# Conditioned layer-norm attention block with an expert-routed feed-forward layer

A Trainium2 kernel in raw Bass, and a series of changes to it. Each change is traced through the code, then its result is given.

The kernel works through batches in software-pipelined slots: the vector and scalar engines normalize and modulate, the tensor engine transposes, projects, scores and mixes, GPSIMD takes powers and scatters rows, and the sync queue loads. Each token's second normalized row, residual row, gate and probability go into a payload buffer, which is scattered to DRAM by expert. A second loop reads tiles of sorted rows, runs the expert's two matmuls with a GELU between, and writes the rows back by token number. Eight PSUM banks (`scores`, `flipped`, `mixed`, `side`, two each) are reused throughout. Each engine has its own instruction stream, and explicit semaphore counts by batch, block or tile order them.

## The inputs

The reference program's inputs, by name, type and shape:

~~~text
L0_attn_inputs: float32 [16, 512, 128]
L0_attn_Wq: float32 [128, 128]
L0_attn_bq: float32 [128]
L0_ffn_Wr: float32 [128, 8]
L0_ffn_br: float32 [8]
L0_ffn_W1: float32 [8, 128, 512]
L0_ffn_W2: float32 [8, 512, 128]
L0_c: float32 [16, 128]
L0_wmod: float32 [128, 768]
~~~

## The kernel

This version passes the check below. Parts that the changes do not touch are left out, as marked.

~~~python
from collections import namedtuple
from contextlib import ExitStack
import concourse.bass as bass
from concourse import mybir
P = 128
F32 = mybir.dt.float32
F32R = mybir.dt.float32r
BF16 = mybir.dt.bfloat16
I32 = mybir.dt.int32
ALU = mybir.AluOpType
ACT = mybir.ActivationFunctionType
AX_X = mybir.AxisListType.X
EPS = 1e-5
PAYLOADS = 5
X_TILES = 6
Batch = namedtuple("Batch", "n p h q r x xr")
def batch_at(n):
    return Batch(n, n % 2, n // 2, n % PAYLOADS, n // PAYLOADS, n % X_TILES, n // X_TILES)
def adaln_block(nc, x_in, Wq, bq, Wr, br, W1, W2, c_in, wmod, out):
    B, S, H = x_in.shape
    E, _, F = W1.shape
    J = S // P
    KF = F // P
    N = B * S
    ROOT = float(H) ** -0.25
    ROW = 3 * H + 4
    ROW_X1, ROW_GATE, ROW_ID, ROW_PROB = H, 2 * H, 3 * H, 3 * H + 1
    TOK = 2 * P
    REGION = N + TOK
    FULL, HALVES = N // TOK, E - 1
    TILES = FULL + HALVES
    RING = 6
    EARLY = 2 * RING
    EARLY_AFTER = B - 6
    assert (EARLY_AFTER * S - E * (TOK - 1) + TOK - 1) // TOK >= EARLY
    REST = FULL - EARLY
    SEGS = 3 * E
    NO_TAIL = (N - E * (TOK - 1) + TOK - 1) // TOK
    assert EARLY + E <= NO_TAIL <= FULL
    assert H == P and J == 4 and F == 512
    rows_dram = nc.dram_tensor("sorted_rows", [E * REGION + TOK, ROW], F32).ap()
    gates_dram = nc.dram_tensor("stored_gates", [B, 2 * H], F32).ap()
    x_view = x_in.rearrange("b (p j) h -> b p (j h)", j=J)
    out_rows = out.rearrange("b s h -> (b s) h")
    with ExitStack() as ctx:
        def sb(name, shape, dt=F32):
            return ctx.enter_context(nc.sbuf_tensor(name, shape, dt))
        def sem(name):
            return ctx.enter_context(nc.semaphore(name))
        scores = [ctx.enter_context(nc.psum_tensor(f"scores{n}", [P, 512], F32)) for n in range(2)]
        flipped = [ctx.enter_context(nc.psum_tensor(f"flipped{n}", [P, 512], F32)) for n in range(2)]
        mixed = [ctx.enter_context(nc.psum_tensor(f"mixed{n}", [P, 512], F32)) for n in range(2)]
        side = [ctx.enter_context(nc.psum_tensor(f"side{n}", [P, 512], F32)) for n in range(2)]
        ident = sb("ident", [P, P])
        upper = sb("upper", [P, P], BF16)
        ones = sb("ones", [P, P], BF16)
        neg_half = sb("neg_half", [P, J])
        region_i = sb("region_i", [P, E + 1], I32)
        region = sb("region", [P, E + 1])
        order_i = sb("order_i", [P, E], I32)
        order = sb("order", [P, E])
        token_id = sb("token_id", [P, B * J], I32)
        tile_i = sb("tile_i", [1, TILES], I32)
        tile_no = sb("tile_no", [1, TILES])
        pad_rows = sb("pad_rows", [P, ROW])
        wq_sb = sb("wq_sb", [P, H])
        bq_sb = sb("bq_sb", [P, 1])
        bq_root = sb("bq_root", [P, 1])
        wr_sb = sb("wr_sb", [P, E])
        br_sb = sb("br_sb", [P, E])
        w1_parts = sb("w1_parts", [P, E, 2, F], F32R)
        up_slot = sb("up_slot", [P, 2, 2, F], F32R)
        down_slot = sb("down_slot", [P, 3, KF, H])
        w2_sb = sb("w2_sb", [P, E * F])
        cond = sb("cond", [B, H])
        cond_e = sb("cond_e", [B, H])
        cond_d = sb("cond_d", [B, H])
        cond_s = sb("cond_s", [B, H])
        silu = sb("silu", [B, H])
        silu_t = sb("silu_t", [P, B])
        wmod_sb = sb("wmod_sb", [P, 6 * H])
        shift1 = sb("shift1", [P, B])
        scale1 = sb("scale1", [P, B])
        shift2 = sb("shift2", [P, B])
        scale2 = sb("scale2", [P, B])
# ... lines 86 to 182 left out
        s_pool = sem("s_pool")
        cond_loaded = sem("cond_loaded")
        s_small = sem("s_small")
        s_small2 = sem("s_small2")
        s_dve0 = sem("s_dve0")
        s_cond_e = sem("s_cond_e")
        s_silu = sem("s_silu")
        s_silu_tp = sem("s_silu_tp")
        s_silu_t = sem("s_silu_t")
        s_cols = sem("s_cols")
        s_rowsp = sem("s_rowsp")
        s_mod = sem("s_mod")
        s_mod_dram = sem("s_mod_dram")
        s_pad0 = sem("s_pad0")
# ... lines 197 to 203 left out
        ln1_stats = sem("ln1_stats")
        ln1_moments = sem("ln1_moments")
        var1_ready = sem("var1_ready")
        rstd1_ready = sem("rstd1_ready")
        offset1_ready = sem("offset1_ready")
        xn_ready = sem("xn_ready")
        xn_flipped = sem("xn_flipped")
        h_ready = sem("h_ready")
        q_projected = sem("q_projected")
        q_ready = sem("q_ready")
        q_hi_ready = sem("q_hi_ready")
        q_split = sem("q_split")
        v_flipped = sem("v_flipped")
# ... lines 217 to 227 left out
        ln2_moments = sem("ln2_moments")
        var2_ready = sem("var2_ready")
        rstd2_ready = sem("rstd2_ready")
        xn2_ready = sem("xn2_ready")
        xn2_flipped = sem("xn2_flipped")
        h2t_ready = sem("h2t_ready")
        logits_ready = sem("logits_ready")
        logit_ready = sem("logit_ready")
        logit_e_ready = sem("logit_e_ready")
        route_link = sem("route_link")
        probability_ready = sem("probability_ready")
        mask_ready = sem("mask_ready")
        places_ready = sem("places_ready")
        place_link = sem("place_link")
        slots_ready = sem("slots_ready")
        seen_ready = sem("seen_ready")
        ids_ready = sem("ids_ready")
        h2_flipped = sem("h2_flipped")
        h2_ready = sem("h2_ready")
        scattered = [sem(f"scattered{n}") for n in range(PAYLOADS)]
        counts_ready = sem("counts_ready")
        early_counted = sem("early_counted")
        early_link = sem("early_link")
        early_ready = sem("early_ready")
# ... lines 252 to 269 left out
        def wait(eng, s, value):
            if value > 0:
                eng.wait_ge(s, value)
        def real(b):
            return 0 <= b.n < B
        def attention_slots(slot):
            for k in range(-2, B):
                slot(k)
        def ffn_slots(slot, first):
            for k in range(first, TILES + 1):
                slot(k)
        def real_tile(t):
            return 0 <= t < TILES
        HALF_TILES = range(TILES - 2 * HALVES + 1, TILES, 2)
        def parts(t):
            return 1 if t in HALF_TILES else 2
        def halves_till(t):
            return sum(n < t for n in HALF_TILES)
        def scattered_till(t):
            return sum(16 * parts(n) for n in range(t % RING, t, RING))
        W1_SPLITS = {k: range(k * E // 2, (k + 1) * E // 2) for k in range(2)}
        block = ctx.enter_context(nc.Block())
        @block.sync
        def _(sp):
            def row(b):
                return slice(b.n, b.n + 1)
            def load_x(b):
                if not real(b):
                    return
                wait(sp, x1_ready, J * (b.n - X_TILES + 1))
                sp.dma_start(x_tile[:, b.x:b.x + 1, :, :].rearrange("p b j h -> p b (j h)"),
                             x_view[row(b)].rearrange("b p f -> p b f")
                             ).then_inc(x_loaded[b.x], 16)
            def load_gate1(b):
                if not real(b):
                    return
                wait(sp, v_ready, b.n - 1)
                sp.dma_start(gate1[:, b.p:b.p + 1, :], gates_dram[row(b), 0:H].unsqueeze(0).to_broadcast([P, 1, H])
                             ).then_inc(gate1_loaded[b.p], 16)
            def load_gate2(b):
                if not real(b):
                    return
                wait(sp, scattered[b.q], 16 * J * b.r)
                sp.dma_start(payload[:, b.q, :, ROW_GATE:ROW_GATE + H],
                             gates_dram[row(b), H:2 * H].unsqueeze(1).to_broadcast([P, J, H])
                             ).then_inc(gate2_loaded[b.q], 16)
            sp.dma_start(cond[:], c_in).then_inc(cond_loaded, 16)
            sp.dma_start(wmod_sb[:], wmod).then_inc(s_small2, 16)
            for n in range(2):
                load_x(batch_at(n))
            sp.wait_ge(s_mod, 1)
            sp.dma_start(gates_dram, gate_rows[:]).then_inc(s_mod_dram, 16)
            sp.wait_ge(s_mod_dram, 16)
            def slot(k):
                load_x(batch_at(k + 4))
                load_gate2(batch_at(k))
# ... lines 326 to 332 left out
            def tile_at(first):
                return rows_dram[bass.ds(first, TOK), :].rearrange("(u p) r -> p u r", p=P)
            def load_early(t):
                wait(sp, y_ready, t - RING + 1)
                first = sp.value_load(early_row[0:1, t:t + 1], min_val=0, max_val=E * REGION)
                sp.dma_start(rows[:, t % RING, :, :], tile_at(first)).then_inc(rows_loaded[t % RING], 16)
# ... lines 339 to 349 left out
            def pad(e):
                first = sp.value_load(tail_row[0:1, e:e + 1], min_val=0, max_val=(E - 1) * REGION + N)
                sp.dma_start(tile_at(first), pad_rows[:].unsqueeze(1).to_broadcast([P, 2, ROW])
                             ).then_inc(tails_filled, 16)
# ... lines 354 to 356 left out
            sp.dma_start(rows_dram[E * REGION:, :].rearrange("(u p) r -> p u r", p=P),
                         pad_rows[:].unsqueeze(1).to_broadcast([P, 2, ROW])).then_inc(tails_filled, 16)
            for k in range(B - 2, B):
                slot(k)
            for n in range(PAYLOADS):
                sp.wait_ge(scattered[n], 16 * J * ((EARLY_AFTER - n + PAYLOADS - 1) // PAYLOADS))
            sp.wait_ge(early_ready, 1)
            for t in range(RING):
# ... lines 365 to 371 left out
            for n in range(PAYLOADS):
                sp.wait_ge(scattered[n], 16 * J * ((B - n + PAYLOADS - 1) // PAYLOADS))
            for t in range(EARLY, TILES):
                if t == NO_TAIL:
# ... lines 376 to 379 left out
                if t - EARLY < E:
                    pad(t - EARLY)
            for k in range(TILES, TILES + RING):
                sp.wait_ge(y_scattered[k % RING], scattered_till(k))
        @block.tensor
        def _(pe):
            pe.wait_ge(s_silu, 1)
            pe.wait_ge(s_consts, 1)
            nc.tensor.transpose(side[0][:, 0:B], silu[:], ident[0:B, 0:B]).then_inc(s_silu_tp, 1)
            pe.wait_ge(s_silu_t, 1)
            pe.wait_ge(s_small2, 16)
            for n, part in enumerate((0, 1, 3, 4)):
                last = nc.tensor.matmul(side[1][:, n * B:(n + 1) * B], wmod_sb[:, part * H:(part + 1) * H],
                                        silu_t[:], start=True, stop=True)
            last.then_inc(s_cols, 1)
            for n, part in enumerate((2, 5)):
                last = nc.tensor.matmul(mixed[1][0:B, n * H:(n + 1) * H], silu_t[:],
                                        wmod_sb[:, part * H:(part + 1) * H], start=True, stop=True)
            last.then_inc(s_rowsp, 1)
            def flip_xn(b):
                if not real(b):
                    return
                pe.wait_ge(xn_ready, b.n + 1)
                if b.n == 0:
                    pe.wait_ge(s_dve0, 6)
                wait(pe, v_ready, b.n)
                for j in range(J):
                    last = nc.tensor.transpose(side[1][:, j * P:(j + 1) * P], xn[:, j, :], ident[:])
                last.then_inc(xn_flipped, 1)
            def project(b):
                if not real(b):
                    return
                pe.wait_ge(h_ready, b.n + 1)
                if b.n == 0:
                    pe.wait_ge(s_small, 64)
                nc.tensor.matmul(side[1][:], wq_sb[:], h_t[:], start=True, stop=True).then_inc(q_projected, 1)
            def flip_v(b):
                if not real(b):
                    return
                pe.wait_ge(q_ready, b.n + 1)
                pe.wait_ge(q_hi_ready, b.n + 1)
                for j in range(J):
                    last = nc.tensor.transpose(side[1][:, j * P:(j + 1) * P],
                                               q_t[:, b.p, j * P:(j + 1) * P], ident[:])
                last.then_inc(v_flipped, 1)
            def score(b, j):
                if not real(b):
                    return
                if j == 0:
                    pe.wait_ge(q_split, b.n + 1)
                wait(pe, exp_done, J * b.n + j - 1)
                mine = slice(j * P, (j + 1) * P)
                o = scores[j % 2][:]
                nc.tensor.matmul(o, q_lo[:, b.p, mine], q_hi[:, b.p, :], start=True, stop=False)
                nc.tensor.matmul(o, q_hi[:, b.p, mine], q_lo[:, b.p, :], start=False, stop=False)
                nc.tensor.matmul(o, q_hi[:, b.p, mine], q_hi[:, b.p, :], start=False, stop=True
                                 ).then_inc(scores_ready, 1)
            def flip_probs(b, j):
                if not real(b):
                    return
                pe.wait_ge(exp_done, J * b.n + j + 1)
                wait(pe, probs_t_ready, J * b.n + j - 1)
                for k in range(J):
                    last = nc.tensor.transpose(flipped[j % 2][:, k * P:(k + 1) * P],
                                               probs[:, j % 2, k * P:(k + 1) * P], ident[:])
                last.then_inc(probs_flipped, 1)
            def mix(b, j):
                if not real(b):
                    return
                pe.wait_ge(probs_t_ready, J * b.n + j + 1)
                if j == 0:
                    pe.wait_ge(v_ready, b.n + 1)
                wait(pe, x1_ready, J * b.n + j - 1)
                for k in range(J):
                    last = nc.tensor.matmul(mixed[j % 2][:, 0:H], probs_t[:, j % 2, k * P:(k + 1) * P],
                                            v_sb[:, b.p, k, :], start=(k == 0), stop=(k == J - 1))
                last.then_inc(attn_done, 1)
            def flip_xn2(b):
                if not real(b):
                    return
                pe.wait_ge(xn2_ready, b.n + 1)
                if b.n > 0:
                    pe.wait_ge(place_link, 3 * (b.n - 1) + 1)
                for j in range(J):
                    last = nc.tensor.transpose(side[0][:, j * P:(j + 1) * P], xn2[:, j, :], ident[:])
                last.then_inc(xn2_flipped, 1)
            def router(b):
                if not real(b):
                    return
                pe.wait_ge(h2t_ready, b.n + 1)
                for j in range(J):
                    last = nc.tensor.matmul(side[0][:, j * E:(j + 1) * E], h2_t[:, j * P:(j + 1) * P],
                                            wr_sb[:], start=True, stop=True)
                last.then_inc(logits_ready, 1)
            def flip_h2(b):
                if not real(b):
                    return
                pe.wait_ge(logit_ready, b.n + 1)
                for j in range(J):
                    last = nc.tensor.transpose(side[0][:, j * P:(j + 1) * P], h2_t[:, j * P:(j + 1) * P],
                                               ident[:])
                last.then_inc(h2_flipped, 1)
            def places(b):
                if not real(b):
                    return
                pe.wait_ge(mask_ready, b.n + 1)
                pe.wait_ge(seen_ready, b.n + 1)
                pe.wait_ge(h2_ready, b.n + 1)
                if b.n == EARLY_AFTER:
                    nc.tensor.matmul(side[0][:, J * E:J * E + E], ones[:], seen[:], start=True, stop=True)
                o = side[0][:, 0:J * E].rearrange("p (j e) -> p j e", e=E)
                nc.tensor.matmul(o, upper[:], mask[:], start=True, stop=False)
                nc.tensor.matmul(o, ones[:], seen[:].unsqueeze(1).to_broadcast([P, J, E]),
                                 start=False, stop=False)
                for d in range(1, J):
                    last = nc.tensor.matmul(o[:, d:J, :], ones[:], mask[:, 0:J - d, :],
                                            start=False, stop=(d == J - 1))
                last.then_inc(places_ready, 1)
            def flip_rows(t):
                if not real_tile(t):
                    return
                pe.wait_ge(rows_loaded[t % RING], 16 * (t // RING + 1))
                if t == 0:
                    pe.wait_ge(v_ready, B)
                wait(pe, f_split, t)
                for u in range(parts(t)):
                    last = nc.tensor.transpose(side[1][:, u * P:(u + 1) * P], rows[:, t % RING, u, 0:H], ident[:])
                last.then_inc(f_flipped, 1)
            def up(t):
                if not real_tile(t):
                    return
                pe.wait_ge(f_split, t + 1)
                pe.wait_ge(up_filled, t + 1)
                if t == 0:
                    pe.wait_ge(exp_done, B * J)
                if t == 1:
                    pe.wait_ge(probs_t_ready, B * J)
                wait(pe, gelu_done, 2 * (t - 1))
                width = P * parts(t)
                chunks = 512 // width
                for f in range(KF):
                    bank = (scores, flipped)[t % 2][f // chunks]
                    o = bank[:, (f % chunks) * width:(f % chunks + 1) * width]
                    hi = up_slot[:, t % 2, 0, f * P:(f + 1) * P]
                    lo = up_slot[:, t % 2, 1, f * P:(f + 1) * P]
                    nc.tensor.matmul(o, hi, f_lo[:, t % 2, 0:width], start=True, stop=False)
                    nc.tensor.matmul(o, lo, f_hi[:, t % 2, 0:width], start=False, stop=False)
                    last = nc.tensor.matmul(o, hi, f_hi[:, t % 2, 0:width], start=False, stop=True)
                    if f % chunks == chunks - 1:
                        last.then_inc(up_done, chunks // 2)
            def down(t):
                if not real_tile(t):
                    return
                pe.wait_ge(gelu_done, 2 * (t + 1))
                pe.wait_ge(down_filled, t + 1)
                if t == 0:
                    pe.wait_ge(x1_ready, B * J)
                wait(pe, gated_ready, 2 * (t - 1))
                for u in range(parts(t)):
                    for f in range(KF):
                        last = nc.tensor.matmul(mixed[t % 2][:, u * H:(u + 1) * H],
                                                hidden[:, t % 2, f, u * P:(u + 1) * P],
                                                down_slot[:, t % 3, f, :], start=(f == 0), stop=(f == KF - 1))
                last.then_inc(down_done, 1)
            def slot(k):
                before2, before, now, after, after2 = (batch_at(k + d) for d in range(-2, 3))
# ... lines 546 to 552 left out
                score(now, 2)
                router(before2)
                flip_probs(now, 1)
                mix(now, 0)
                score(now, 3)
                flip_v(after)
                flip_h2(before2)
                if ending:
                    flip_rows(1)
                flip_probs(now, 2)
                mix(now, 1)
                score(after, 0)
                flip_probs(now, 3)
# ... lines 566 to 572 left out
            def ffn_slot(k):
                flip_rows(k + 2)
                up(k + 1)
                down(k)
            last_but_one, last_one = batch_at(B - 2), batch_at(B - 1)
            mix(last_one, 3)
            router(last_but_one)
            down(0)
            flip_h2(last_but_one)
            up(1)
            places(last_but_one)
            flip_rows(2)
            down(1)
            flip_xn2(last_one)
            up(2)
            router(last_one)
            flip_rows(3)
            down(2)
            flip_h2(last_one)
            up(3)
            places(last_one)
            flip_rows(4)
            down(3)
            pe.wait_ge(seen_ready, B + 1)
            nc.tensor.matmul(side[0][:, 0:E], ones[:], seen[:], start=True, stop=True).then_inc(counts_ready, 1)
            flip_rows(5)
            up(4)
            ffn_slots(ffn_slot, 4)
        @block.scalar
        def _(act):
            act.wait_ge(cond_loaded, 16)
            nc.scalar.activation(cond_e[:], cond[:], ACT.Exp, scale=-1.0).then_inc(s_cond_e, 1)
            act.dma_start(wq_sb[:], Wq).then_inc(s_small, 16)
            act.dma_start(bq_sb[:], bq.rearrange("(p a) -> p a", a=1)).then_inc(s_small, 16)
            act.dma_start(wr_sb[:], Wr).then_inc(s_small, 16)
            act.dma_start(br_sb[:], br.rearrange("(a e) -> a e", a=1).to_broadcast([P, E])).then_inc(s_small, 16)
            def normalize1(b):
                if not real(b):
                    return
                act.wait_ge(offset1_ready, b.n + 1)
                act.wait_ge(x_loaded[b.x], 16 * (b.xr + 1))
                wait(act, xn_flipped, b.n)
                for j in range(J):
                    last = nc.scalar.activation(xn[:, j, :], x_tile[:, b.x, j, :], ACT.Identity,
                                                bias=offset1[:, b.p, j:j + 1], scale=rstd1[:, b.p, j:j + 1])
                last.then_inc(xn_ready, 1)
            def input_t(b):
                if not real(b):
                    return
                act.wait_ge(xn_flipped, b.n + 1)
                if b.n == 0:
                    act.wait_ge(s_dve0, 6)
                wait(act, q_projected, b.n)
                col = slice(b.n, b.n + 1)
                nc.scalar.activation(h_t[:], side[1][:], ACT.Identity, bias=shift1[:, col],
                                     scale=scale1[:, col]).then_inc(h_ready, 1)
            def query(b):
                if not real(b):
# ... lines 631 to 636 left out
                nc.scalar.activation(q_t[:, b.p, :], side[1][:], ACT.Identity, bias=bq_sb[:, 0:1]
                                     ).then_inc(q_ready, 1)
                if b.n == 0:
                    act.wait_ge(bias_ready, 1)
                nc.scalar.activation(q_hi[:, b.p, :], side[1][:], ACT.Identity, bias=bq_root[:, 0:1], scale=ROOT
                                     ).then_inc(q_hi_ready, 1)
            def exps(b, j):
                if not real(b):
                    return
                act.wait_ge(max_found, J * b.n + j + 1)
                wait(act, probs_flipped, J * b.n + j - 1)
                wait(act, x1_ready, J * (b.n - 2) + j + 1)
                c = b.p * J + j
                nc.scalar.activation(probs[:, j % 2, :], scores[j % 2][:], ACT.Exp, bias=row_max[:, c:c + 1],
                                     accum_out=den[:, c:c + 1]).then_inc(exp_done, 1)
            def copy_probs(b, j):
                if not real(b):
                    return
                act.wait_ge(probs_flipped, J * b.n + j + 1)
                wait(act, attn_done, J * b.n + j - 1)
                nc.scalar.activation(probs_t[:, j % 2, :], flipped[j % 2][:], ACT.Copy).then_inc(probs_t_ready, 1)
            def router_input(b):
                if not real(b):
                    return
                act.wait_ge(xn2_flipped, b.n + 1)
                wait(act, h2_flipped, b.n)
                col = slice(b.n, b.n + 1)
                nc.scalar.activation(h2_t[:], side[0][:], ACT.Identity, bias=shift2[:, col],
                                     scale=scale2[:, col]).then_inc(h2t_ready, 1)
            def ffn_input(b):
                if not real(b):
                    return
                act.wait_ge(h2_flipped, b.n + 1)
                wait(act, scattered[b.q], 16 * J * b.r)
                nc.scalar.activation(payload[:, b.q, :, 0:H], side[0][:].rearrange("p (j h) -> p j h", j=J),
                                     ACT.Copy).then_inc(h2_ready, 1)
            def logit_exp(b):
                if not real(b):
                    return
                act.wait_ge(logit_ready, b.n + 1)
                nc.scalar.activation(logit_e[:], logit[:], ACT.Exp, scale=-1.0).then_inc(logit_e_ready, 1)
            def split_w1_hi(e):
                act.wait_ge(w1_loaded, 16)
                nc.scalar.activation(w1_parts[:, e, 0, :], w1_parts[:, e, 1, :].bitcast(F32), ACT.Copy).then_inc(w1_half, 1)
            def split_hi(t):
                if not real_tile(t):
                    return
                act.wait_ge(f_flipped, t + 1)
                wait(act, up_done, 2 * (t - 1))
                nc.scalar.activation(f_hi[:, t % 2, 0:P * parts(t)], side[1][:, 0:P * parts(t)], ACT.Copy).then_inc(f_hi_ready, 1)
            def gelu(t):
                if not real_tile(t):
# ... lines 689 to 695 left out
                for half in range(2):
# ... lines 697 to 699 left out
                    nc.scalar.activation(hidden[:, t % 2, 2 * half:2 * half + 2, :].rearrange("p f t -> p (f t)"),
                                         (scores, flipped)[t % 2][half][:], ACT.Gelu).then_inc(gelu_done, 1)
            def slot(k):
                before2, before, now, after, after2 = (batch_at(k + d) for d in range(-2, 3))
# ... lines 704 to 706 left out
                query(after)
                if ending:
                    split_hi(0)
                exps(now, 2)
                copy_probs(now, 1)
                logit_exp(before2)
                exps(now, 3)
                ffn_input(before2)
                if ending:
                    split_hi(1)
                copy_probs(now, 2)
                normalize1(after2)
                exps(after, 0)
# ... lines 720 to 726 left out
            attention_slots(slot)
            def ffn_slot(k):
                split_hi(k + 2)
                gelu(k + 1)
            last_but_one, last_one = batch_at(B - 2), batch_at(B - 1)
            logit_exp(last_but_one)
            ffn_input(last_but_one)
            gelu(1)
            split_hi(2)
            router_input(last_one)
            gelu(2)
            split_hi(3)
            logit_exp(last_one)
            ffn_input(last_one)
            gelu(3)
            split_hi(4)
            ffn_slots(ffn_slot, 3)
        @block.vector
        def _(dve):
            def ln1(b):
                if not real(b):
                    return
                wait(dve, x_loaded[b.x], 16 * (b.xr + 1))
                for j in range(J):
                    nc.vector.bn_stats(stats1[:, b.p, j, :], x_tile[:, b.x, j, :]).then_inc(ln1_stats, 1)
                for j in range(J):
                    wait(dve, ln1_stats, J * b.n + j + 1)
                    nc.vector.bn_aggr(moments1[:, b.p, j, :], stats1[:, b.p, j, :]).then_inc(ln1_moments, 1)
            def variance1(b):
                if not real(b):
                    return
                dve.wait_ge(ln1_moments, J * b.n + J)
                nc.vector.tensor_scalar_mul(neg_mean1[:, b.p, :], moments1[:, b.p, :, 0], -1.0)
                nc.vector.tensor_scalar_add(var1[:, b.p, :], moments1[:, b.p, :, 1], EPS).then_inc(var1_ready, 1)
            dve.wait_ge(s_cond_e, 1)
            nc.vector.tensor_scalar_add(cond_d[:], cond_e[:], 1.0).then_inc(s_dve0, 1)
            dve.wait_ge(s_dve0, 1)
            nc.vector.reciprocal(cond_s[:], cond_d[:]).then_inc(s_dve0, 1)
            dve.wait_ge(s_dve0, 2)
            nc.vector.tensor_tensor(silu[:], cond[:], cond_s[:], ALU.mult).then_inc(s_silu, 1)
            ln1(batch_at(0))
            variance1(batch_at(0))
            dve.wait_ge(s_silu_tp, 1)
            nc.vector.tensor_copy(silu_t[:], side[0][:, 0:B]).then_inc(s_silu_t, 1)
            ln1(batch_at(1))
            variance1(batch_at(1))
            dve.wait_ge(s_cols, 1)
            nc.vector.tensor_copy(shift1[:], side[1][:, 0:B]).then_inc(s_dve0, 1)
            nc.vector.tensor_scalar_add(scale1[:], side[1][:, B:2 * B], 1.0).then_inc(s_dve0, 1)
            nc.vector.tensor_copy(shift2[:], side[1][:, 2 * B:3 * B]).then_inc(s_dve0, 1)
            nc.vector.tensor_scalar_add(scale2[:], side[1][:, 3 * B:4 * B], 1.0).then_inc(s_dve0, 1)
            dve.wait_ge(s_rowsp, 1)
            g = mixed[1][0:B, 0:2 * H]
            nc.vector.tensor_scalar(gate_sign[:], g, 0.0, 2.0, ALU.is_ge, ALU.mult).then_inc(s_dve0, 1)
            nc.vector.tensor_scalar_mul(gate_neg[:], g, -1.0).then_inc(s_dve0, 1)
            dve.wait_ge(s_dve0, 8)
            nc.vector.scalar_tensor_tensor(gate_size[:], g, 0.25, gate_neg[:], ALU.max, ALU.max).then_inc(s_dve0, 1)
            dve.wait_ge(s_dve0, 9)
            nc.vector.scalar_tensor_tensor(gate_rows[:], gate_sign[:], -1.0, gate_size[:], ALU.add, ALU.mult
                                           ).then_inc(s_mod, 1)
            dve.wait_ge(s_consts, 5)
            nc.vector.tensor_copy(region[:], region_i[:])
            nc.vector.tensor_copy(order[:], order_i[:])
            nc.vector.tensor_copy(tile_no[:], tile_i[:]).then_inc(s_dve0, 1)
            nc.vector.memset(seen[:], 0.0).then_inc(seen_ready, 1)
            dve.wait_ge(s_small, 64)
            nc.vector.tensor_scalar_mul(bq_root[:], bq_sb[:], ROOT).then_inc(bias_ready, 1)
            def split_q(b):
                if not real(b):
                    return
                dve.wait_ge(q_hi_ready, b.n + 1)
                nc.vector.scalar_tensor_tensor(q_lo[:, b.p, :], q_t[:, b.p, :], ROOT, q_hi[:, b.p, :].bitcast(F32),
                                               ALU.mult, ALU.subtract).then_inc(q_split, 1)
            def values(b):
                if not real(b):
                    return
                dve.wait_ge(v_flipped, b.n + 1)
                dve.wait_ge(gate1_loaded[b.p], 16 * (b.h + 1))
                nc.vector.tensor_tensor(v_sb[:, b.p, :, :], side[1][:].rearrange("p (j h) -> p j h", j=J),
                                        gate1[:, b.p, :].unsqueeze(1).to_broadcast([P, J, H]), ALU.mult
                                        ).then_inc(v_ready, 1)
            def find_max(b, j):
                if not real(b):
                    return
                dve.wait_ge(scores_ready, J * b.n + j + 1)
                c = b.p * J + j
                nc.vector.tensor_reduce(row_max[:, c:c + 1], scores[j % 2][:], AX_X, ALU.max, negate=True
                                        ).then_inc(max_found, 1)
            def invert_den(b, pair):
                if not real(b):
                    return
                dve.wait_ge(exp_done, J * b.n + 2 * pair + 2)
                c = b.p * J + 2 * pair
                nc.vector.reciprocal(den_inv[:, c:c + 2], den[:, c:c + 2]).then_inc(den_ready, 1)
            def residual(b, j):
                if not real(b):
                    return
                if j == 0:
                    wait(dve, scattered[b.q], 16 * J * b.r)
                dve.wait_ge(den_ready, 2 * b.n + j // 2 + 1)
                dve.wait_ge(attn_done, J * b.n + j + 1)
                c = b.p * J + j
                nc.vector.scalar_tensor_tensor(payload[:, b.q, j, ROW_X1:ROW_X1 + H], mixed[j % 2][:, 0:H], den_inv[:, c:c + 1],
                                               x_tile[:, b.x, j, :], ALU.mult, ALU.add).then_inc(x1_ready, 1)
            def ln2_stats_of(b, j):
                if not real(b):
                    return
                wait(dve, x1_ready, J * b.n + j + 1)
                nc.vector.bn_stats(stats2[:, b.p, j, :], payload[:, b.q, j, ROW_X1:ROW_X1 + H]).then_inc(ln2_stats, 1)
            def ln2_moments_of(b, j):
                if not real(b):
                    return
                wait(dve, ln2_stats, J * b.n + j + 1)
                nc.vector.bn_aggr(moments2[:, b.p, j, :], stats2[:, b.p, j, :]).then_inc(ln2_moments, 1)
                if j == J - 1:
                    dve.wait_ge(ln2_moments, J * b.n + J)
                    nc.vector.tensor_scalar_add(var2[:, b.p, :], moments2[:, b.p, :, 1], EPS).then_inc(var2_ready, 1)
            def normalize2(b, js):
# ... lines 845 to 850 left out
                                                   rstd2[:, b.p, j:j + 1], ALU.subtract, ALU.mult)
                if js[-1] == J - 1:
                    last.then_inc(xn2_ready, 1)
            def add_bias(b):
                if not real(b):
                    return
                dve.wait_ge(logits_ready, b.n + 1)
                nc.vector.tensor_tensor(logit[:].rearrange("p (j e) -> p j e", e=E),
                                        side[0][:, 0:J * E].rearrange("p (j e) -> p j e", e=E),
                                        br_sb[:].unsqueeze(1).to_broadcast([P, J, E]), ALU.add
                                        ).then_inc(logit_ready, 1)
            def wide(a):
                return a.unsqueeze(2).to_broadcast([P, J, E])
            def choose(b, part):
                if not real(b):
                    return
# ... lines 867 to 872 left out
                if part == 1:
                    nc.vector.tensor_reduce(least_d[:], at_expert, AX_X, ALU.min).then_inc(route_link, 1)
                if part == 2:
                    nc.vector.tensor_tensor(at_max[:], at_expert, wide(least_d[:]), ALU.is_equal
                                            ).then_inc(route_link, 1)
                    wait(dve, scattered[b.q], 16 * J * b.r)
                    nc.vector.reciprocal(payload[:, b.q, :, ROW_PROB], least_d[:]).then_inc(probability_ready, 1)
                if part == 3:
                    nc.vector.tensor_tensor(ranked[:], at_max[:], order[:].unsqueeze(1).to_broadcast([P, J, E]),
# ... lines 882 to 939 left out
            def split_lo(t):
                if not real_tile(t):
                    return
                dve.wait_ge(f_hi_ready, t + 1)
                nc.vector.tensor_sub(f_lo[:, t % 2, 0:P * parts(t)], side[1][:, 0:P * parts(t)],
                                     f_hi[:, t % 2, 0:P * parts(t)].bitcast(F32)
                                     ).then_inc(f_split, 1)
# ... lines 947 to 963 left out
            def early_step_of(ins):
                linked[0] += 1
                ins.then_inc(early_link, 1)
                dve.wait_ge(early_link, linked[0])
# ... lines 968 to 1066 left out
            def step(ins):
                done[0] += 1
                ins.then_inc(plan_link, 1)
                dve.wait_ge(plan_link, done[0])
# ... lines 1071 to 1140 left out
            def ffn_slot(k):
                fill_slots(k + 2)
                split_lo(k + 2)
                finish(k - 1)
# ... lines 1145 to 1156 left out
            fill_slots(2)
            for part in range(3):
                choose_slots(last_but_one, part)
            split_lo(2)
            finish(0)
            fill_slots(3)
            add_bias(last_one)
            finish(1)
            split_lo(3)
            for part in range(6):
                choose(last_one, part)
            fill_slots(4)
            for part in range(3):
                choose_slots(last_one, part)
# ... lines 1171 to 1182 left out
        def _(pool):
            nc.gpsimd.memset(ident[:], 0.0).then_inc(s_pool, 1)
            nc.gpsimd.memset(upper[:], 1.0).then_inc(s_pool, 1)
            nc.gpsimd.memset(ones[:], 1.0)
# ... lines 1187 to 1201 left out
            def invert1(b):
                if not real(b):
                    return
                pool.wait_ge(var1_ready, b.n + 1)
                nc.gpsimd.tensor_tensor(rstd1[:, b.p, :], var1[:, b.p, :], neg_half[:], ALU.pow
                                        ).then_inc(rstd1_ready, 1)
                pool.wait_ge(rstd1_ready, b.n + 1)
                nc.gpsimd.tensor_tensor(offset1[:, b.p, :], neg_mean1[:, b.p, :], rstd1[:, b.p, :], ALU.mult
                                        ).then_inc(offset1_ready, 1)
            def invert2(b):
                if not real(b):
                    return
                pool.wait_ge(var2_ready, b.n + 1)
                nc.gpsimd.tensor_tensor(rstd2[:, b.p, :], var2[:, b.p, :], neg_half[:], ALU.pow
                                        ).then_inc(rstd2_ready, 1)
            def token_ids(b):
                if not real(b):
                    return
                wait(pool, scattered[b.q], 16 * J * b.r)
                nc.gpsimd.tensor_copy(payload[:, b.q, :, ROW_ID].bitcast(I32), token_id[:, b.n * J:(b.n + 1) * J]
                                      ).then_inc(ids_ready, 1)
# ... lines 1223 to 1235 left out
            def split_w1_lo(e):
                pool.wait_ge(w1_half, e + 1)
                nc.gpsimd.tensor_sub(w1_parts[:, e, 1, :], w1_parts[:, e, 1, :].bitcast(F32),
                                     w1_parts[:, e, 0, :].bitcast(F32)
                                     ).then_inc(w1_split, 1)
            def slot(k):
                before2, before, after2 = batch_at(k - 2), batch_at(k - 1), batch_at(k + 2)
                invert1(after2)
                invert2(before)
                token_ids(before2)
                for e in W1_SPLITS.get(k, ()):
                    split_w1_lo(e)
                scatter(before2)
            attention_slots(slot)
            def write_out(t):
                if not real_tile(t):
                    return
                wait(pool, y_ready, t + 1)
                for u in range(parts(t)):
                    nc.gpsimd.indirect_dma_start(
                        out_rows, bass.IndirectOffsetOnAxis(ap=tokens[:, t % RING, u:u + 1], axis=0),
                        y_out[:, t % RING, u, :], None, bounds_check=N - 1, oob_is_err=False
                    ).then_inc(y_scattered[t % RING], 16)
            def ffn_slot(k):
                write_out(k - 1)
# ... lines 1261 to 1267 left out
_INS = ["L0_attn_inputs", "L0_attn_Wq", "L0_attn_bq", "L0_ffn_Wr", "L0_ffn_br", "L0_ffn_W1", "L0_ffn_W2", "L0_c",
        "L0_wmod"]
def kernel(**inputs):
# ... lines 1271 to 1276 left out
    for name in _INS:
        a = _np.ascontiguousarray(inputs[name])
        arrays[f"in_{name}_dram"] = a
        args.append(nc.dram_tensor(f"in_{name}_dram", a.shape, _mybir.dt.from_np(a.dtype), kind="ExternalInput").ap())
    shape = arrays["in_L0_attn_inputs_dram"].shape
    args.append(nc.dram_tensor("out_0_dram", shape, _mybir.dt.float32, kind="ExternalOutput").ap())
# ... lines 1283 to 1286 left out
~~~

## The check

Each version is built for the chip and then run in the instruction-level simulator with its race detector on. The run must end, and the outputs must be finite and agree with the reference within bounds. A version can fail by a data race (a PSUM bank conflict among them), a semaphore race, a deadlock, NaN or inf, wrong values, a read of memory that it has not written, or a refusal by the build. The simulator fills memory that was never written with NaN and refuses most reads of bytes that still belong to an earlier tile.

## Change 1, to the kernel above

~~~diff
--- before.py
+++ after.py
@@ -207,6 +207,8 @@
         rstd1_ready = sem("rstd1_ready")
         offset1_ready = sem("offset1_ready")
         xn_ready = sem("xn_ready")
+        xn0_act = sem("xn0_act")
+        xn0_dve = sem("xn0_dve")
         xn_flipped = sem("xn_flipped")
         h_ready = sem("h_ready")
         q_projected = sem("q_projected")
@@ -313,10 +315,9 @@
                 sp.dma_start(payload[:, b.q, :, ROW_GATE:ROW_GATE + H],
                              gates_dram[row(b), H:2 * H].unsqueeze(1).to_broadcast([P, J, H])
                              ).then_inc(gate2_loaded[b.q], 16)
-            sp.dma_start(cond[:], c_in).then_inc(cond_loaded, 16)
+            load_x(batch_at(0))
             sp.dma_start(wmod_sb[:], wmod).then_inc(s_small2, 16)
-            for n in range(2):
-                load_x(batch_at(n))
+            load_x(batch_at(1))
             sp.wait_ge(s_mod, 1)
             sp.dma_start(gates_dram, gate_rows[:]).then_inc(s_mod_dram, 16)
             sp.wait_ge(s_mod_dram, 16)
@@ -389,23 +390,26 @@
             pe.wait_ge(s_silu_t, 1)
             pe.wait_ge(s_small2, 16)
             for n, part in enumerate((0, 1, 3, 4)):
-                last = nc.tensor.matmul(side[1][:, n * B:(n + 1) * B], wmod_sb[:, part * H:(part + 1) * H],
+                last = nc.tensor.matmul(mixed[0][:, n * B:(n + 1) * B], wmod_sb[:, part * H:(part + 1) * H],
                                         silu_t[:], start=True, stop=True)
             last.then_inc(s_cols, 1)
-            for n, part in enumerate((2, 5)):
-                last = nc.tensor.matmul(mixed[1][0:B, n * H:(n + 1) * H], silu_t[:],
-                                        wmod_sb[:, part * H:(part + 1) * H], start=True, stop=True)
-            last.then_inc(s_rowsp, 1)
             def flip_xn(b):
                 if not real(b):
                     return
-                pe.wait_ge(xn_ready, b.n + 1)
-                if b.n == 0:
-                    pe.wait_ge(s_dve0, 6)
+                wait(pe, xn_ready, b.n)
                 wait(pe, v_ready, b.n)
                 for j in range(J):
+                    if b.n == 0:
+                        pe.wait_ge((xn0_act, xn0_dve)[j // 2], j % 2 + 1)
                     last = nc.tensor.transpose(side[1][:, j * P:(j + 1) * P], xn[:, j, :], ident[:])
                 last.then_inc(xn_flipped, 1)
+                if b.n == 0:
+                    gate_products()
+            def gate_products():
+                for n, part in enumerate((2, 5)):
+                    last = nc.tensor.matmul(mixed[1][0:B, n * H:(n + 1) * H], silu_t[:],
+                                            wmod_sb[:, part * H:(part + 1) * H], start=True, stop=True)
+                last.then_inc(s_rowsp, 1)
             def project(b):
                 if not real(b):
                     return
@@ -600,6 +604,7 @@
             ffn_slots(ffn_slot, 4)
         @block.scalar
         def _(act):
+            act.dma_start(cond[:], c_in).then_inc(cond_loaded, 16)
             act.wait_ge(cond_loaded, 16)
             nc.scalar.activation(cond_e[:], cond[:], ACT.Exp, scale=-1.0).then_inc(s_cond_e, 1)
             act.dma_start(wq_sb[:], Wq).then_inc(s_small, 16)
@@ -612,10 +617,13 @@
                 act.wait_ge(offset1_ready, b.n + 1)
                 act.wait_ge(x_loaded[b.x], 16 * (b.xr + 1))
                 wait(act, xn_flipped, b.n)
-                for j in range(J):
+                for j in range(J // 2 if b.n == 0 else J):
                     last = nc.scalar.activation(xn[:, j, :], x_tile[:, b.x, j, :], ACT.Identity,
                                                 bias=offset1[:, b.p, j:j + 1], scale=rstd1[:, b.p, j:j + 1])
-                last.then_inc(xn_ready, 1)
+                    if b.n == 0:
+                        last.then_inc(xn0_act, 1)
+                if b.n > 0:
+                    last.then_inc(xn_ready, 1)
             def input_t(b):
                 if not real(b):
                     return
@@ -769,12 +777,16 @@
             dve.wait_ge(s_silu_tp, 1)
             nc.vector.tensor_copy(silu_t[:], side[0][:, 0:B]).then_inc(s_silu_t, 1)
             ln1(batch_at(1))
+            dve.wait_ge(offset1_ready, 1)
+            for j in range(J // 2, J):
+                nc.vector.tensor_scalar(xn[:, j, :], x_tile[:, 0, j, :], rstd1[:, 0, j:j + 1], offset1[:, 0, j:j + 1],
+                                        ALU.mult, ALU.add).then_inc(xn0_dve, 1)
             variance1(batch_at(1))
             dve.wait_ge(s_cols, 1)
-            nc.vector.tensor_copy(shift1[:], side[1][:, 0:B]).then_inc(s_dve0, 1)
-            nc.vector.tensor_scalar_add(scale1[:], side[1][:, B:2 * B], 1.0).then_inc(s_dve0, 1)
-            nc.vector.tensor_copy(shift2[:], side[1][:, 2 * B:3 * B]).then_inc(s_dve0, 1)
-            nc.vector.tensor_scalar_add(scale2[:], side[1][:, 3 * B:4 * B], 1.0).then_inc(s_dve0, 1)
+            nc.vector.tensor_copy(shift1[:], mixed[0][:, 0:B]).then_inc(s_dve0, 1)
+            nc.vector.tensor_scalar_add(scale1[:], mixed[0][:, B:2 * B], 1.0).then_inc(s_dve0, 1)
+            nc.vector.tensor_copy(shift2[:], mixed[0][:, 2 * B:3 * B]).then_inc(s_dve0, 1)
+            nc.vector.tensor_scalar_add(scale2[:], mixed[0][:, 3 * B:4 * B], 1.0).then_inc(s_dve0, 1)
             dve.wait_ge(s_rowsp, 1)
             g = mixed[1][0:B, 0:2 * H]
             nc.vector.tensor_scalar(gate_sign[:], g, 0.0, 2.0, ALU.is_ge, ALU.mult).then_inc(s_dve0, 1)
~~~

The change moves the `cond` load to the scalar queue, puts the modulation columns in `mixed[0]`, runs the gate products after the first `flip_xn`, and shares batch 0's `xn` between two engines. Two things are to be checked: whether `xn0_act`, `xn0_dve` and the lowered `xn_ready` count cover every block `flip_xn` reads, and whether `mixed[0]` is read out before `mix` overwrites it.

With `J` = 4, `normalize1` of batch 0 writes blocks 0 and 1 and increments `xn0_act` after each. The vector engine, behind `dve.wait_ge(offset1_ready, 1)`, writes blocks 2 and 3 and increments `xn0_dve` after each. In `flip_xn` the wait `(xn0_act, xn0_dve)[j // 2], j % 2 + 1` asks for `xn0_act` 1 and 2, then `xn0_dve` 1 and 2, one count per block read. Batches 1 to n give `xn_ready` n increments, and `wait(pe, xn_ready, b.n)` asks for n. Every block is covered.

The reads of `mixed[0]` into `shift1`, `scale1`, `shift2` and `scale2` take `s_dve0` from 2 to 6. `input_t` of batch 0 keeps `act.wait_ge(s_dve0, 6)` before it makes `h_t`. The first `mix` into `mixed[0]` waits for `probs_t_ready` ≥ 1, from probabilities whose scores come out of that `h_t`, so it starts after count 6.

The moved gate products close no circle: `flip_xn` needs `xn0_dve`, and those writes stand ahead of `dve.wait_ge(s_rowsp, 1)`.

Verdict: it passes the check.

Result: the version passed the check.

## Change 2, to the kernel above

~~~diff
--- before.py
+++ after.py
@@ -51,7 +51,8 @@
         flipped = [ctx.enter_context(nc.psum_tensor(f"flipped{n}", [P, 512], F32)) for n in range(2)]
         mixed = [ctx.enter_context(nc.psum_tensor(f"mixed{n}", [P, 512], F32)) for n in range(2)]
         side = [ctx.enter_context(nc.psum_tensor(f"side{n}", [P, 512], F32)) for n in range(2)]
-        ident = sb("ident", [P, P])
+        ident_wr = sb("ident_wr", [P, P + E])
+        ident = ident_wr[:, 0:P]
         upper = sb("upper", [P, P], BF16)
         ones = sb("ones", [P, P], BF16)
         neg_half = sb("neg_half", [P, J])
@@ -66,7 +67,7 @@
         wq_sb = sb("wq_sb", [P, H])
         bq_sb = sb("bq_sb", [P, 1])
         bq_root = sb("bq_root", [P, 1])
-        wr_sb = sb("wr_sb", [P, E])
+        wr_sb = ident_wr[:, P:P + E]
         br_sb = sb("br_sb", [P, E])
         w1_parts = sb("w1_parts", [P, E, 2, F], F32R)
         up_slot = sb("up_slot", [P, 2, 2, F], F32R)
~~~

The change replaces the separate tensors `ident` and `wr_sb` with two column ranges of one tensor, `ident_wr`. Two things are to be checked: whether the writes that build `ident` and the load of `wr_sb` stay in disjoint columns, and whether every use of `ident[:]` and `wr_sb[:]` still addresses the same elements under the same waits.

`ident` is `ident_wr[:, 0:P]`, columns 0 to 127, and `wr_sb` is `ident_wr[:, P:P + E]`, columns 128 to 127 + E. `nc.gpsimd.memset(ident[:], 0.0)`, like any write spelled through `ident`, starts from the first slice. `act.dma_start(wr_sb[:], Wr)` writes the second, E elements on each of 128 partitions. No element belongs to both slices, so the load needs no order against the build of the identity.

Both slices keep dim 0 as the partitions; only the row pitch becomes P + E. `ident[0:B, 0:B]` and `ident[:]` name the same rows and columns of the identity, and `wr_sb[:]` is still 128 by E. The first transpose keeps `pe.wait_ge(s_consts, 1)`. The loads of `wq_sb`, `bq_sb`, `wr_sb` and `br_sb` add 4 × 16 = 64 to `s_small`. `project` of batch 0 and the vector engine, ahead of `bq_root`, both wait for 64, and `router` reads `wr_sb` only after `h2t_ready`, which depends on that batch's attention. Elements and waits are kept.

Verdict: it passes the check.

Result: the version passed the check.

## Change 3, on top of change 1

~~~diff
--- before.py
+++ after.py
@@ -617,13 +617,10 @@
                 act.wait_ge(offset1_ready, b.n + 1)
                 act.wait_ge(x_loaded[b.x], 16 * (b.xr + 1))
                 wait(act, xn_flipped, b.n)
-                for j in range(J // 2 if b.n == 0 else J):
+                for j in range(J):
                     last = nc.scalar.activation(xn[:, j, :], x_tile[:, b.x, j, :], ACT.Identity,
                                                 bias=offset1[:, b.p, j:j + 1], scale=rstd1[:, b.p, j:j + 1])
-                    if b.n == 0:
-                        last.then_inc(xn0_act, 1)
-                if b.n > 0:
-                    last.then_inc(xn_ready, 1)
+                last.then_inc(xn_ready, 1)
             def input_t(b):
                 if not real(b):
                     return
~~~

The change makes `normalize1` write all four blocks of `xn` for every batch and signal `xn_ready`, with no increment of `xn0_act`. Two things are to be checked: whether the waits in `flip_xn` on `xn0_act` and `xn_ready` match the increments that remain, and whether batch 0's `xn[:, 2:4, :]` has a single writer or ordered writers.

`flip_xn` of batch 0 waits for `xn0_act` ≥ 1 before block 0, and the diff removes `last.then_inc(xn0_act, 1)`, so the count stays at 0 and the transposes never issue. `xn_ready` now counts batch 0 as well, so `wait(pe, xn_ready, b.n)` asks for one less than the batch's own increment. These are faults, but a parked tensor queue becomes a deadlock only when the other engines have no work left, and the writes of `xn` run before that.

For batch 0 the scalar engine now writes blocks 0 to 3, while the vector engine's `range(J // 2, J)` still writes blocks 2 and 3. Both are released by the same `offset1_ready` ≥ 1. `wait(act, xn_flipped, b.n)` has the value 0 and emits nothing, and ahead of its own writes of `xn` neither engine waits for a count the other makes after its write. Block 2 has two unordered writers: a data race on `xn`. Both compute x times `rstd1` plus `offset1`, so on a chip the overlap alone leaves valid values; the missing `xn0_act` would hang it.

Verdict: it fails with a data race.

Result: the version failed with a data race.

~~~text
RaceCondition: Single-core race (core 0)
WRITE(xn) without proper synchronization with prior op WRITE(xn) which is DVE instruction #23, but this WRITE is only synchronized with DVE instructions through #13.
Prior Instruction I-4819 : DVE TensorScalarPtr wait:S[offset1_ready]>=1 out=[dt.float32@xn_set+256:[[512, 128], [1, 128]]] in=[dt.float32@x_tile_set+256:[[3072, 128], [1, 128]], dt.float32@rstd1_set+2:[[8, 128], [1, 1]], dt.float32@offset1_set+2:[[8, 128], [1, 1]]] op0=AluOpType.mult reverse0=False op1=AluOpType.add reverse1=False apply_transpose=False is_tensor_scalar_addr=False is_scalar_tensor_tensor=False is_tensor_tensor_scan=False negate_second_output=False  update:S[xn0_dve]++1
[cut]
~~~
